# A change to a kernel

A Trainium2 kernel in raw Bass. Each change is traced through the code before it is run; then its result is given, and at the end why.

## The inputs

From the reference program:

~~~python
kernel_name = 'mk_gnn_resnorm_d2_gnn_r8_cd8d7b'
~~~

The reference program's inputs, by name, type and shape:

~~~text
x: float32 [1250, 1024]
src: int32 [40000]
dst: int32 [40000]
edge_type_2: int32 [40000]
L0_gnn_ln_weight: float32 [1024]
L0_gnn_W_rel: float32 [2, 1024, 286]
L0_gnn_W_root: float32 [1024, 286]
L0_gnn_conv_bias: float32 [286]
L0_gnn_wo_weight: float32 [286, 1024]
L1_gnn_ln_in_g: float32 [1024]
L1_gnn_ln_in_b: float32 [1024]
L1_gnn_W1: float32 [1024, 512]
L1_gnn_b1: float32 [512]
L1_gnn_W2: float32 [512, 256]
L1_gnn_b2: float32 [256]
L1_gnn_layer_Wa: float32 [3, 256, 256]
L1_gnn_layer_ba: float32 [3, 256]
L1_gnn_layer_Wb: float32 [3, 256, 256]
L1_gnn_layer_bb: float32 [3, 256]
L1_gnn_layer_ng: float32 [3, 256]
L1_gnn_layer_nb: float32 [3, 256]
L1_gnn_Wd1: float32 [256, 512]
L1_gnn_bd1: float32 [512]
L1_gnn_Wd2: float32 [512, 1024]
L1_gnn_bd2: float32 [1024]
L1_gnn_out_g: float32 [1024]
L1_gnn_out_b: float32 [1024]
~~~

## The kernel

This version passes the check below. Parts that the changes do not touch are left out, as marked.

~~~python
from contextlib import ExitStack
import concourse.bass as bass
from concourse import mybir
ALU = mybir.AluOpType
ACT = mybir.ActivationFunctionType
AX = mybir.AxisListType
F32 = mybir.dt.float32
F32R = mybir.dt.float32r
F16 = mybir.dt.float16
BF16 = mybir.dt.bfloat16
I32 = mybir.dt.int32
N, D, E = 1250, 1024, 40000
P = 125
T = N // P
PM = P // 16 * 16
KD = D // 128
R, F = 2, 286
FW = 3 * F
FH = FW // 2
FA = F // 2
YH = 2 * F + 4
FB = [128, 128, F - 256]
J = 4
H = 2
JH = J // H
LOW = 128
G = E // (P * J)
GP = G + 4
W = 12
NW = -(-N // W)
C = T * W
ND = N + 24
# ... lines 33 to 41 stand in the diff
def graph_kernel(nc, x, src, dst, typ, ln_w, w_rel, w_root, conv_b, wo, g_in, b_in, w1, b1, w2, b2,
                 wa, ba, wb, bb, ng, nb, wd1, bd1, wd2, bd2, g_out, b_out, out):
    with ExitStack() as ctx:
# ... lines 45 to 47 left out
        def size(shape, dt):
            n = 2 if dt in (F16, BF16) else 4
            for k in shape[1:]:
                n *= k
            return -(-n // 32) * 32
        def stack(base, items):
            got = []
            for name, shape, dt in items:
                got.append(at(base, name, shape, dt))
                base += size(shape, dt)
            return got, base
        (adj, ident, eps0, epsc, xt, seln, bign, rs0, zero, rc), base = stack(top[0], [
            ("adj", [P, R, T, ND], F32R), ("ident", [128, 128], F32), ("eps0", [P, 1], F32),
            ("epsc", [P, 1], F32), ("xt", [P, D], F32), ("seln", [1, 2], I32), ("bign", [1, 2], I32), ("rs0", [P, 1], F32), ("zero", [P, 1], F32), ("rc", [P, 2, 2], F32)])
# ... lines 62 to 85 stand in the diff
            ("ybuf", [P, 5, F], F32), ("yT", [128, 3, P], F32), ("tails", [P, 64], F32), ("mv", [P, T, 4], F32),
# ... lines 87 to 92 stand in the diff
        adj1_end = top[0] + size([P, R, T, ND], F32)
        (w1_s, w2_s, xh, hT, r1T), end3 = stack(adj1, [
            ("w1_s", [128, KD, H1], F32), ("w2_s", [128, K1, HB], F32), ("xh", [P, 2, D], F32),
            ("hT", [128, KD, 2 * P], F32), ("r1T", [128, K1, 2 * P], F32)])
        (rT, wd1_s, wd2_s, nb_b, wb_s), end = stack(adj1, [
            ("rT", [128, K2, N], F32), ("wd1_s", [128, K2, H1], F32), ("wd2_s", [128, K1, D], F32),
            ("nb_b", [P, L, HB], F32), ("wb_s", [128, K2, HB], F32)])
        z_base = max(end, end3)
        (zT,), end = stack(z_base, [("zT", [128, K2, N], F32)])
        assert end <= adj1_end, (end, adj1_end)
        adj_x = at(top[0], "adj_x", [P, R, T, ND], F32)
# ... lines 104 to 113 left out
        (w5, junk), end = stack(y_base + size([P, T, HB], F32) + size([128, K2, HB], F32) + size([128, K1, 2 * P], F32), [
            ("w5", [P, 2, D], F32), ("junk", [P, D], F32)])
        assert end <= end4
        (dT_odd,), end = stack(y_base + size([P, T, HB], F32) + size([128, K2, HB], F32), [("dT_odd", [128, K1, 2 * P], F32)])
# ... lines 118 to 124 left out
        pb = ctx.enter_context(nc.psum_tensor("banks", [128, 8, 512], F32))
        def sem(name):
            return ctx.enter_context(nc.semaphore(name))
        def tiled(a):
            return a.rearrange("(t p) d -> t p d", p=P)
        def column(a):
            return a.rearrange("(k p) -> p k", p=128)
# ... lines 132 to 138 stand in the diff
        w1_in = [sem(f"w1_in{f}") for f in range(K1)]
        iotas, adj_zero, small_set = sem("iotas"), sem("adj_zero"), sem("small_set")
        prep, edges_ready, edges_ps, codes_ready = (sem("prep"), sem("edges_ready"), sem("edges_ps"),
# ... lines 142 to 148 stand in the diff
                                                    sem("s_counts_mm"), sem("s_added"))
        adj_done = sem("adj_done")
        agg_mm, root_b, cnt_max, cnt_rcp, rel0_added, pre_elu, neg_part, elu_parts, elu_done = (
            sem(n) for n in ("agg_mm", "root_b", "cnt_max", "cnt_rcp", "rel0_added", "pre_elu",
                             "neg_part", "elu_parts", "elu_done"))
        adj_sum, adj_self, yT_ps, yT_copied, wo_mm, res_done, res_stats, res_mv = (
            sem(n) for n in ("adj_sum", "adj_self", "yT_ps", "yT_copied", "wo_mm", "res_done",
                             "res_stats", "res_mv"))
        ln1_sd, ln1_rstd, ln1_shift, x1_ready, x1_stats, x1_mv, ln2_sd, ln2_rstd, ln2_shift = (
            sem(n) for n in ("ln1_sd", "ln1_rstd", "ln1_shift", "x1_ready", "x1_stats", "x1_mv",
                             "ln2_sd", "ln2_rstd", "ln2_shift"))
        xh_ready, xhT_ps, hT_lo, hT_hi, r1_mm, r1_done, h_mm, h_done = (
            sem(n) for n in ("xh_ready", "xhT_ps", "hT_lo", "hT_hi", "r1_mm", "r1_done", "h_mm",
                             "h_done"))
        z_mm, z_lo, z_hi, wa_mm, r_lo, r_hi, wb_mm, z_b, z_stats, z_mv, z_sd, z_rstd = (
# ... lines 164 to 167 left out
        y_split, ones_set, crowd, big_ready, wide_set = (sem("y_split"), sem("ones_set"), sem("crowd"), sem("big_ready"),
# ... lines 169 to 172 left out
        o_gain, o_res, f_sq, f_mv, f_sd, f_rstd, f_shift, f_done, xo_done = (
            sem(n) for n in ("o_gain", "o_res", "f_sq", "f_mv", "f_sd", "f_rstd", "f_shift", "f_done",
                             "xo_done"))
        tails_set = sem("tails_set")
        half_done, out_half = sem("half_done"), sem("out_half")
        out_done = [sem(f"out_done{u}") for u in range(2)]
        def window(b, q):
            return pb[0:P, b, q * R * C:(q + 1) * R * C].rearrange("p (r b w) -> p r b w", r=R, w=W)
        def wait_apart(eng, s, value):
            eng.wait_ge(s, 1)
# ... lines 183 to 205 stand in the diff
            sp.wait_ge(proj_mm, 1 + 2 * T)
            sp.dma_start(cb_b[:], spread(conv_b)).then_inc(cb_in, 16)
            sp.dma_start(wo_s[:, 0:2, :], wo[0:256].rearrange("(k p) d -> p k d", p=128)).then_inc(wo_in, 16)
            for q in range(2):
                sp.dma_start(wo_s[32 * q:32 * q + FB[2], 2, q * 512:(q + 1) * 512],
                             wo[256:F, q * 512:(q + 1) * 512]).then_inc(wo_in, 16)
            vectors = ((g_c, g_in), (b_c, b_in), (b1_c, b1), (bd1_c, bd1))
# ... lines 213 to 225 left out
            for f in range(K1):
                cols = slice(f * 128, (f + 1) * 128)
# ... lines 228 to 254 left out
            for t in range(T - 1):
                sp.wait_ge(f_done, t + 1)
                for rows in row_parts:
                    sp.dma_start(out_t[t][rows], ot[rows, t % 2]).then_inc(out_done[t % 2], 16)
            sp.wait_ge(f_done, T)
            for rows in row_parts:
                sp.dma_start(out_t[T - 1][rows, 512:D], ot[rows, (T - 1) % 2, 512:D]).then_inc(out_done[(T - 1) % 2], 16)
# ... lines 262 to 264 left out
        @block.gpsimd
        def _(pool):
            pool.iota(iota_r[:], [[1, 128]], base=0, channel_multiplier=0,
# ... lines 268 to 283 stand in the diff
                    pool.wait_ge(xhT_ps, 2 * t - 2)
                pool.tensor_scalar(xh[:, t % 2], x1(t), small2[:, 2, t:t + 1], small2[:, 3, t:t + 1],
                                   ALU.mult, ALU.add).then_inc(xh_ready, 1)
            def low_part(t, made):
                pool.wait_ge(hi_done, made)
                pool.tensor_tensor(h_lo[:, t], h[:, t], h_hi[:, t], ALU.subtract).then_inc(lo_done, 1)
            def with_bd2(t):
                pool.wait_ge(xh_ready, t + 1)
                pool.tensor_tensor(x1(t), x1(t), bd2_b[:], ALU.add).then_inc(xb_done, 1)
# ... lines 293 to 311 left out
            for t in range(T):
                if t >= 2:
                    pool.wait_ge(o_res, t - 1)
                pool.tensor_tensor(x_bo[:, t % 2], x1(t), bo_b[:], ALU.add).then_inc(xo_done, 1)
        @block.scalar
# ... lines 317 to 364 stand in the diff
                act.activation(ybuf[:, 3], ybuf[:, 0], ACT.Relu).then_inc(elu_parts, 1)
            def turned(t):
                act.wait_ge(yT_ps, t + 1)
                act.wait_ge(wo_mm, 1 + 2 * t)
                act.copy(yT[:, 0:2].rearrange("p k n -> p (k n)"), pb[:, 4, 0:2 * P])
                act.copy(yT[0:64, 2], pb[0:64, 4, 2 * P:3 * P]).then_inc(yT_copied, 1)
            def first_sd(t):
                act.wait_ge(res_mv, t + 1)
                act.activation(small2[:, 0, t:t + 1], mv[:, t, 1:2], ACT.Sqrt, bias=epsc[:, 0:1]).then_inc(ln1_sd, 1)
            def first_norm(t):
                act.wait_ge(ln1_shift, t + 1)
                act.activation(x1(t), x1(t), ACT.Identity, scale=small2[:, 0, t:t + 1],
                               bias=small2[:, 1, t:t + 1]).then_inc(x1_ready, 1)
# ... lines 378 to 380 left out
            def weigh_first(c):
                act.wait_ge(r1_mm, 1 + c * K1)
                act.wait_ge(xhT_ps, c * 4 + 1)
                for i in range(4):
                    ins = act.activation(hT[:, i, 0:P], pb[:, 0, i * P:(i + 1) * P], ACT.Identity,
                                         scale=g_c[:, i:i + 1], bias=b_c[:, i:i + 1])
# ... lines 387 to 459 left out
            def relus(c, blocks):
                for f in blocks:
# ... lines 462 to 464 left out
                    act.activation((dT, dT_odd)[c % 2][:, f], pb[:, f % 2, 0:2 * P], ACT.Relu,
                                   bias=bd1_c[:, f:f + 1]).then_inc(d1_done, 1)
            def deviation(t, m, mean, squares, done):
                u = t % 2
                act.wait_ge(mean, t + 1)
                act.activation(junk[:], s5[:, u], ACT.Square, bias=mv5[:, u, m + 1:m + 2],
                               accum_out=sd5[:, u, m + 1:m + 2]).then_inc(squares, 1)
                act.wait_ge(squares, t + 1)
                act.activation(sd5[:, u, m:m + 1], sd5[:, u, m + 1:m + 2], ACT.Sqrt, bias=epsc[:, 0:1],
                               scale=1.0 / D).then_inc(done, 1)
# ... lines 475 to 478 left out
            def last_norm(t):
# ... lines 480 to 482 left out
                act.activation(ot[:, t % 2], s5[:, t % 2], ACT.Identity, scale=rs5[:, t % 2, 1:2],
                               bias=rs5[:, t % 2, 2:3]).then_inc(f_done, 1)
# ... lines 485 to 527 left out
            act.activation(ot[:, u, 0:512], s5[:, u, 0:512], ACT.Identity, scale=rs5[:, u, 1:2],
                           bias=rs5[:, u, 2:3]).then_inc(half_done, 1)
            act.wait_ge(half_done, 1)
            for rows in row_parts:
                act.dma_start(out_t[t][rows, 0:512], ot[rows, u, 0:512]).then_inc(out_half, 16)
        @block.tensor
# ... lines 534 to 590 stand in the diff
                    pe.transpose(pb[:, 4, i * P:(i + 1) * P], ybuf[:, 4, i * 128:(i + 1) * 128], ident[0:P, 0:P])
                pe.transpose(pb[0:64, 4, 2 * P:3 * P], tails[:], ident[0:P, 0:P]).then_inc(yT_ps, 1)
            def project(t):
# ... lines 594 to 600 left out
                for q in range(2):
                    rows = slice(32 * q, 32 * q + FB[2])
# ... lines 603 to 638 left out
            def relations(kind, a):
                for t in range(T):
# ... lines 641 to 643 left out
                    for s in range(T):
# ... lines 645 to 648 left out
                        for r in range(R):
# ... lines 650 to 653 left out
                            ins = pe.matmul(pb[0:P, b + r, w0:w0 + F], mine, y_lo[:, s, r * F:(r + 1) * F].bitcast(kind),
                                            start=False, stop=(s == T - 1))
                    ins.then_inc(agg_mm, 1)
                    if t == 1:
# ... lines 658 to 668 stand in the diff
                relations(F32, adj_x)
            with pe.Else():
                pe.wait_ge(adj_done, 1)
                relations(F32R, adj)
# ... lines 673 to 685 left out
            def aggregate(s):
# ... lines 687 to 693 left out
                with pe.Else():
                    for s_last, c, f, part in passes(s):
                        c0, n = CH[c]
# ... lines 697 to 701 left out
            def first(i, c):
                c0, n = CH[c]
# ... lines 704 to 808 left out
            for c in range(1, T // 2):
                last = c + 1 == T // 2
# ... lines 811 to 818 left out
                decode_2(c, 1, 0)
                if c + 2 < T // 2:
                    turn_h(c + 2)
# ... lines 822 to 879 stand in the diff
                    "p q (o j) -> p q o j", o=1).broadcast_to([P, H, n, JH])
            def both(a, n):
                return a[:].rearrange("p (o n) j -> p o n j", o=1).broadcast_to([P, H, n, JH])
            def lows(g, b):
                return dve.tensor_tensor(oh_low[:, b], both(iota_l, LOW), spread_out(edge[:, 0], g, LOW), ALU.is_equal)
            def codes(g, b, code):
                return dve.tensor_tensor(oh_code[:, b], both(iota_c, R * C), spread_out(code, g, R * C), ALU.is_equal)
            for g in range(2):
                lows(g, g)
                codes(g, g, edge[:, 1]).then_inc(onehots, 1)
            crowds = [0]
            def sift(ins):
                ins.then_inc(crowd, 1)
# ... lines 893 to 968 stand in the diff
                dve.wait_ge(cb_in, 16)
                dve.wait_ge(y_copied, 1 + T)
                dve.memset(tails[:], 0.0).then_inc(tails_set, 1)
# ... lines 972 to 975 left out
            def relations(t, b, adj):
                dve.tensor_tensor(sums, y_root[:, t], cb_b[:], ALU.add).then_inc(root_b, 1)
# ... lines 978 to 989 left out
                cols = slice(t * P, (t + 1) * P)
                dve.tensor_tensor(adj[:, 0, :, cols], adj[:, 0, :, cols], adj[:, 1, :, cols], ALU.add).then_inc(adj_sum, 1)
# ... lines 992 to 994 left out
                dve.scalar_tensor_tensor(elu[:, 0:256], exps[:, 0:256], -1.0, above[:, 0:256], ALU.add, ALU.add)
                dve.scalar_tensor_tensor(tails[:].rearrange("p (q n) -> p q n", q=2)[:, :, 0:FB[2]], twice(exps), -1.0,
                                         twice(above), ALU.add, ALU.add).then_inc(elu_done, 1)
                dve.wait_ge(adj_sum, t + 1)
# ... lines 999 to 1005 stand in the diff
                dve.bn_stats(st2[:, 0], x1(t)[:, 0:512])
                dve.bn_stats(st2[:, 1], x1(t)[:, 512:D]).then_inc(res_stats, 1)
# ... lines 1008 to 1010 left out
            def shift(t, m, r, sd, rstd, done):
                dve.wait_ge(sd, t + 1)
                dve.reciprocal(small2[:, r, t:t + 1], small2[:, r, t:t + 1]).then_inc(rstd, 1)
                dve.wait_ge(rstd, t + 1)
# ... lines 1015 to 1041 left out
            def aggregated(adj):
                for t in range(T):
                    relations(t, t % 2, adj)
                    last = t == T - 1
# ... lines 1046 to 1085 left out
            def row(a, i):
                return a[:, bass.ds(i, 1)].rearrange("p o d -> p (o d)")
# ... lines 1088 to 1189 left out
~~~

## The check

Each version is built for the chip and then run in the instruction-level simulator with its race detector on. The run must end, and the outputs must be finite and agree with the reference within bounds. A version can fail by a data race, a semaphore race, a deadlock, NaN or inf, wrong values, a read of memory that it has not written, or a refusal by the build. The simulator fills memory that was never written with NaN and refuses most reads of bytes that still belong to an earlier tile.

## Change 1, to the kernel above

~~~diff
--- before.py
+++ after.py
@@ -33,9 +33,9 @@
 H1, HB, L = 512, 256, 3
 K1, K2 = H1 // 128, HB // 128
 SPAN = 16
-FAR = 4096
-ROUND = 1.5 * 2 ** 23
-UG = G // T
+ROUND = 1.5 * 2 ** 18
+UG = KD + 1
+QK = 4
 CH = [(0, 250), (250, 500), (750, 500)]
 LAG = 3
 EPS0, EPS = 1e-6, 1e-5
@@ -62,24 +62,25 @@
         y_base = base
         (y_hi, y_lo, y_root), base = stack(base, [
             ("y_hi", [P, T, YH], F32R), ("y_lo", [P, T, 2 * F], F32R), ("y_root", [P, T, F], F32)])
-        rows = [(n, [G, J * P], d) for n, d in (
-            ("src_i", I32), ("dst_i", I32), ("typ_i", I32), ("e_low", F32), ("e_code", F32),
-            ("e_base", F32), ("e_far", F32), ("e_rel", F32))]
-        (src_i, dst_i, typ_i, e_low, e_code, e_base, e_far, e_rel, e_blk, gmin, iota_r, gaps), end = stack(
-            y_base, rows + [("e_blk", [G, J * P], F32), ("gmin", [G, H + 1], F32), ("iota_r", [128, 128], F32), ("gaps", [1, 2, 160], F32)])
-        assert end <= base - size([P, 1], F32) - size([P, T, F], F32) and end > y_base
+        lo_base = y_base + size([P, T, YH], F32R)
+        (junk1,), end = stack(lo_base + 8 * 4 * 2 * F, [("junk1", [P, D], F32)])
+        assert end <= base - size([P, T, F], F32)
+        (src_i, dst_i, typ_i, e_code, e_mark, bounds, lnw8, iota_r), end = stack(base - size([P, T, F], F32), [
+            (n, [G, J * P], d) for n, d in (("src_i", I32), ("dst_i", I32), ("typ_i", I32), ("e_code", F32), ("e_mark", F32))] + [
+            ("bounds", [G, 2 * H], F32), ("lnw8", [KD, 128], F32), ("iota_r", [128, 128], F32)])
+        assert end <= base
+        (e_low, e_blk, gaps, ends), end = stack(lo_base + 4 * 4 * 2 * F, [
+            ("e_low", [G, J * P], F32), ("e_blk", [G, J * P], F32), ("gaps", [1, 480], F32), ("ends", [1, 2, H * G], F32)])
+        assert end <= lo_base + 8 * 4 * 2 * F
         p1 = base
-        (w_all, xn, xnT, oh_low, oh_code, iota_c, iota_l, iota_i, edge, farE, codeF, lnw,
-         mini, small1, signs), end1 = stack(p1, [
+        (w_all, xn, xnT, oh_low, oh_code, iota_c, iota_l, iota_i, edge, farC, codeF, lnw,
+         mini, miniF, small1, signs), end1 = stack(p1, [
              ("w_all", [128, KD, FW], F32), ("xn", [P, D], F32), ("xnT", [128, KD, P], F32),
              ("oh_low", [P, 2, H, LOW, JH], BF16), ("oh_code", [P, 2, H, R * C, JH], BF16),
              ("iota_c", [P, R * C, JH], F16), ("iota_l", [P, LOW, JH], F16), ("iota_i", [128, 1], F32),
-             ("edge", [P, 2, GP, J], F16), ("farE", [P, 2, GP, J], F32),
+             ("edge", [P, 2, GP, J], F16), ("farC", [P, GP, J], F32),
              ("codeF", [P, GP, J], F16), ("lnw", [128, KD], F32),
-             ("mini", [1, GP * H], I32), ("small1", [P, 8], F32), ("signs", [1, 8], F32)])
-        xn_base = p1 + size([128, KD, FW], F32)
-        (codeS, maskS), end = stack(xn_base, [("codeS", [P, GP, J], F32), ("maskS", [P, 2, GP, J], F32)])
-        assert end <= xn_base + size([P, D], F32)
+             ("mini", [1, GP * H], I32), ("miniF", [1, GP * H], F32), ("small1", [P, 8], F32), ("signs", [1, 8], F32)])
         root_base = p1 - size([P, T, F], F32)
         (x1_rest, x1_first, wo_s, cb_b, ybuf, yT, tails, mv, small2, st2, b2_b, g_c, b_c, b1_c, ba_c, bd1_c), end2 = stack(root_base, [
             ("x1_rest", [P, 3, D], F32), ("x1_first", [P, 6, D], F32), ("wo_s", [128, 3, D], F32), ("cb_b", [P, F], F32),
@@ -87,6 +88,8 @@
             ("small2", [P, 4, T + 2], F32), ("st2", [P, 2, 6], F32),
             ("b2_b", [P, HB], F32), ("g_c", [128, KD], F32), ("b_c", [128, KD], F32),
             ("b1_c", [128, K1], F32), ("ba_c", [128, K2], F32), ("bd1_c", [128, K1], F32)])
+        def x_of(v):
+            return (xt, xn)[v]
         def x1(t):
             return x1_first[:, t] if t < 6 else x1_rest[:, t - 6] if t < 9 else xt[:]
         adj1 = top[0] + size([P, T, ND], F32)
@@ -132,7 +135,13 @@
         def spread(a):
             return a.rearrange("(o d) -> o d", o=1).broadcast_to([P, a.shape[0]])
         x_t, out_t = tiled(x), tiled(out)
-        lnw_in, consts_in, edges_in, x_in, w_in = sem("lnw_in"), sem("consts_in"), sem("edges_in"), sem("x_in"), sem("w_in")
+        lnw_in, consts_in, x_in = sem("lnw_in"), sem("consts_in"), sem("x_in")
+        src_in, dst_in, typ_in = sem("src_in"), sem("dst_in"), sem("typ_in")
+        x_even, x_odd = sem("x_even"), sem("x_odd")
+        xs_in = (x_even, x_odd)
+        w_in = [sem(f"w_in{q}") for q in range(QK)]
+        lnw_ps, lnw_set, lows_ready, far_copied, ends_set, far_ready = (
+            sem("lnw_ps"), sem("lnw_set"), sem("lows_ready"), sem("far_copied"), sem("ends_set"), sem("far_ready"))
         cb_in = sem("cb_in")
         wo_in, w2_in, wab_in, wd_in, rows_in, fin_in = (sem("wo_in"), sem("w2_in"), sem("wab_in"),
                                                         sem("wd_in"), sem("rows_in"), sem("fin_in"))
@@ -142,7 +151,7 @@
                                                     sem("codes_ready"))
         onehots, counts_mm, first_added, counts_free = (sem("onehots"), sem("counts_mm"), sem("first_added"),
                                                         sem("counts_free"))
-        xn_sq, xn_sd, xn_rstd, xn_ready = sem("xn_sq"), sem("xn_sd"), sem("xn_rstd"), sem("xn_ready")
+        xn_sq, xn_sd, xn_rstd = sem("xn_sq"), sem("xn_sd"), sem("xn_rstd")
         xnT_ps, xnT_copied, proj_mm, y_copied = (sem("xnT_ps"), sem("xnT_copied"), sem("proj_mm"),
                                                  sem("y_copied"))
         s_codes, s_onehots, s_counts_mm, s_added = (sem("s_codes"), sem("s_onehots"),
@@ -183,23 +192,36 @@
             eng.wait_ge(s, value)
         block = ctx.enter_context(nc.Block())
         row_parts = (slice(0, PM), slice(PM, P))
+        def load_w(eng, q):
+            ks = slice(q * KD // QK, (q + 1) * KD // QK)
+            part = slice(ks.start * 128, ks.stop * 128)
+            eng.dma_start(w_all[:, ks, 0:F], w_root[part].rearrange("(k p) f -> p k f", p=128)).then_inc(w_in[q], 16)
+            for r in range(R):
+                eng.dma_start(w_all[:, ks, (r + 1) * F:(r + 2) * F],
+                              w_rel[r, part].rearrange("(k p) f -> p k f", p=128)).then_inc(w_in[q], 16)
+        def zeros(n):
+            return zero[:, 0:1].broadcast_to([P, n])
         @block.sync
         def _(sp):
-            for a, d in ((src_i, src), (dst_i, dst), (typ_i, typ)):
-                sp.dma_start(a[:], d.rearrange("(g e) -> g e", g=G)).then_inc(edges_in, 16)
-            for rows in row_parts:
-                sp.dma_start(xt[rows], x_t[0][rows]).then_inc(x_in, 16)
-            with nc.allow_non_contiguous_dma(reason="vectors onto the partitions, 4 bytes each"):
-                sp.dma_start(lnw[:], column(ln_w)).then_inc(lnw_in, 16)
-            sp.dma_start(w_all[:, :, 0:F], w_root.rearrange("(k p) f -> p k f", p=128)).then_inc(w_in, 16)
-            for r in range(R):
-                sp.dma_start(w_all[:, :, (r + 1) * F:(r + 2) * F],
-                             w_rel[r].rearrange("(k p) f -> p k f", p=128)).then_inc(w_in, 16)
-            with sp.Fori(1, T) as t:
-                sp.wait_ge(xn_ready, t)
+            def load_x(t, v):
                 for rows in row_parts:
-                    sp.dma_start(xt[rows], x_t[bass.ds(t, 1), rows].rearrange("o p d -> (o p) d")).then_inc(x_in, 16)
-            sp.wait_ge(xn_ready, T)
+                    sp.dma_start(x_of(v)[rows], x_t[t][rows]).then_inc(xs_in[v], 16)
+            load_x(0, 0)
+            sp.dma_start(lnw8[:], ln_w.rearrange("(k p) -> k p", p=128)).then_inc(lnw_in, 16)
+            load_w(sp, 1)
+            for a, d, done in ((dst_i, dst, dst_in), (src_i, src, src_in), (typ_i, typ, typ_in)):
+                sp.dma_start(a[:], d.rearrange("(g e) -> g e", g=G)).then_inc(done, 16)
+            load_w(sp, 2)
+            load_w(sp, 3)
+            load_x(1, 1)
+            with sp.Fori(0, T // 2 - 1) as i:
+                for v in range(2):
+                    sp.wait_ge(xnT_ps, i * 4 + 2 * v + 2)
+                    sp.wait_ge(xn_sq, i * 2 + v + 1)
+                    for rows in row_parts:
+                        sp.dma_start(x_of(v)[rows], x_t[bass.ds(i * 2 + v + 2, 1), rows].rearrange("o p d -> (o p) d")).then_inc(xs_in[v], 16)
+            sp.wait_ge(xnT_ps, 2 * T - 2)
+            sp.wait_ge(xn_sq, T - 1)
             for rows in row_parts:
                 sp.dma_start(xt[rows], x_t[0][rows]).then_inc(x_in, 16)
             sp.wait_ge(adj_done, 1)
@@ -268,16 +290,17 @@
                       allow_small_or_imprecise_dtypes=True).then_inc(iotas, 1)
             pool.iota(iota_i[:], [[0, 1]], base=0, channel_multiplier=1,
                       allow_small_or_imprecise_dtypes=True).then_inc(iotas, 1)
-            pool.iota(iota_l[:], [[1, LOW], [0, JH]], base=0, channel_multiplier=0,
+            pool.iota(iota_c[:], [[16, R], [1, T], [32, W], [0, JH]], base=0, channel_multiplier=0,
                       allow_small_or_imprecise_dtypes=True).then_inc(iotas, 1)
-            pool.iota(iota_c[:], [[1, R * C], [0, JH]], base=0, channel_multiplier=0,
-                      allow_small_or_imprecise_dtypes=True).then_inc(iotas, 1)
-            pool.wait_ge(small_set, 4)
-            for b in range(T):
+            pool.wait_ge(small_set, 3)
+            for r, b in [(1, b) for b in range(5, T)] + [(0, 8), (0, 9)]:
                 for q in range(4):
                     cols = slice(q * (ND // 4), ND if q == 3 else (q + 1) * (ND // 4))
-                    ins = pool.tensor_copy(adj[:, 0, b, cols], zero[:, 0:1].broadcast_to([P, cols.stop - cols.start]))
+                    ins = pool.tensor_copy(adj[:, r, b, cols], zeros(cols.stop - cols.start))
             ins.then_inc(adj_zero, 1)
+            for c0 in (0, YH - 2):
+                pool.tensor_scalar(y_hi[:, :, c0:c0 + 2], zero[:, 0:1].rearrange("p (a b) -> p a b", a=1).broadcast_to([P, T, 2]),
+                                   1.0, None, ALU.add).then_inc(ones_set, 1)
             def second_norm(t):
                 pool.wait_ge(ln2_shift, t + 1)
                 if t >= 2:
@@ -317,48 +340,74 @@
         def _(act):
             for s in (xnT_copied, y_copied, hT_lo, r1_done, d1_done):
                 act.sem_inc(s, 1)
-            act.wait_ge(small_set, 4)
-            act.activation(adj[:, 1].rearrange("p b d -> p (b d)"),
-                           zero[:, 0:1].broadcast_to([P, T * ND]), ACT.Copy).then_inc(adj_zero, 1)
-            def root_norm(t):
-                act.wait_ge(x_in, (t + 1) * 32)
-                act.activation(xn[:], xt[:], ACT.Square, accum_out=small1[:, 0:1]).then_inc(xn_sq, 1)
+            load_w(act, 0)
+            def filled(b):
+                return act.activation(adj[:, 0, b], zeros(ND), ACT.Copy)
+            def squares(t, v):
+                act.wait_ge(xs_in[v], (t // 2 + 1) * 32 if isinstance(t, int) else t)
+                act.activation(junk1[:], x_of(v)[:], ACT.Square, accum_out=small1[:, v:v + 1]).then_inc(xn_sq, 1)
+            def root_of(t, v):
                 act.wait_ge(xn_sq, t + 1)
-                act.activation(small1[:, 1:2], small1[:, 0:1], ACT.Sqrt, bias=eps0[:, 0:1],
+                act.activation(small1[:, 2 + v:3 + v], small1[:, v:v + 1], ACT.Sqrt, bias=eps0[:, 0:1],
                                scale=1.0 / D).then_inc(xn_sd, 1)
-                act.wait_ge(xn_rstd, t + 1)
-                act.activation(xn[:], xt[:], ACT.Copy, scale=small1[:, 2:3]).then_inc(xn_ready, 1)
             def weigh(q):
                 for i in range(4):
                     k = 4 * q + i
                     ins = act.activation(xnT[:, k], pb[:, 6 + q, i * P:(i + 1) * P], ACT.Copy,
                                          scale=lnw[:, k:k + 1])
                 ins.then_inc(xnT_copied, 1)
-            def tile_of_1(t, v, last):
+            def evacuate(t, v):
+                wait_apart(act, proj_mm, 1 + t * 2 + 2)
+                act.wait_ge(xn_rstd, t + 1)
+                root, hi = y_root[:, bass.ds(t, 1)], y_hi[:, bass.ds(t, 1)]
+                root, hi = root.rearrange("p o f -> p (o f)"), hi.rearrange("p o f -> p (o f)")
+                rstd = small1[:, 4 + v:5 + v]
+                act.activation(root, pb[0:P, 2 + 2 * v, 0:F], ACT.Copy, scale=rstd)
+                act.activation(hi[:, 2:2 + FA], pb[0:P, 2 + 2 * v, F:FH], ACT.Copy, scale=rstd)
+                act.activation(hi[:, 2 + FA:2 + 2 * F], pb[0:P, 3 + 2 * v, 0:FH], ACT.Copy, scale=rstd).then_inc(y_copied, 1)
+            def tile_of_1(t, v, uses, last):
                 act.wait_ge(xnT_ps, t * 2 + 2)
                 act.wait_ge(proj_mm, 1 + t * 2)
                 weigh(1)
                 if not last:
-                    root_norm(t + 1)
+                    act.wait_ge(xs_in[1 - v], uses)
+                    act.activation(junk1[:], x_of(1 - v)[:], ACT.Square,
+                                   accum_out=small1[:, 1 - v:2 - v]).then_inc(xn_sq, 1)
+                    act.wait_ge(xn_rstd, t)
+                    root_of(t + 1, 1 - v)
                     act.wait_ge(xnT_ps, t * 2 + 3)
                     act.wait_ge(proj_mm, 1 + t * 2 + 1)
                     weigh(0)
-                wait_apart(act, proj_mm, 1 + t * 2 + 2)
-                root, hi = y_root[:, bass.ds(t, 1)], y_hi[:, bass.ds(t, 1)]
-                root, hi = root.rearrange("p o f -> p (o f)"), hi.rearrange("p o f -> p (o f)")
-                act.copy(root, pb[0:P, 2 + 2 * v, 0:F])
-                act.copy(hi[:, 2:2 + FA], pb[0:P, 2 + 2 * v, F:FH])
-                act.copy(hi[:, 2 + FA:2 + 2 * F], pb[0:P, 3 + 2 * v, 0:FH]).then_inc(y_copied, 1)
-            root_norm(0)
-            act.wait_ge(lnw_in, 16)
+                evacuate(t, v)
+            act.wait_ge(small_set, 1)
+            act.activation(small1[:, 6:7], eps0[:, 0:1], ACT.Sqrt)
+            act.wait_ge(small_set, 3)
+            filled(0)
+            act.wait_ge(lnw_ps, 1)
+            act.copy(lnw[:], pb[:, 4, 480:480 + KD]).then_inc(lnw_set, 1)
+            act.wait_ge(lnw_set, 1)
             act.wait_ge(xnT_ps, 1)
             weigh(0)
+            act.wait_ge(xnT_ps, 2)
+            weigh(1)
+            squares(0, 0)
+            root_of(0, 0)
+            for b in range(1, 8):
+                ins = filled(b)
+            ins.then_inc(adj_zero, 1)
+            act.wait_ge(xnT_ps, 3)
+            act.wait_ge(proj_mm, 1 + 1)
+            weigh(0)
+            act.wait_ge(edges_ps, 1)
+            act.copy(farC[:, 0:G], pb[0:P, 1, 0:J * G].rearrange("p (j g) -> p g j", j=J)).then_inc(far_copied, 1)
+            squares(1, 1)
+            root_of(1, 1)
             act.wait_ge(codes_ready, 1)
+            evacuate(0, 0)
             with act.Fori(0, T // 2 - 1) as i:
-                for v in range(2):
-                    tile_of_1(i * 2 + v, v, False)
-            tile_of_1(T - 2, 0, False)
-            tile_of_1(T - 1, 1, True)
+                tile_of_1(i * 2 + 1, 1, i * 32 + 64, False)
+                tile_of_1(i * 2 + 2, 0, i * 32 + 64, False)
+            tile_of_1(T - 1, 1, None, True)
             def elu_parts_of(t):
                 act.wait_ge(neg_part, t + 1)
                 act.activation(ybuf[:, 2], ybuf[:, 1], ACT.Exp)
@@ -534,57 +583,81 @@
         def _(pe):
             for s in (proj_mm, wo_mm, r1_mm, h_mm, d1_mm, d2_mm,):
                 pe.sem_inc(s, 1)
-            pe.wait_ge(small_set, 5)
-            pe.wait_ge(edges_ready, 1)
-            for f, a in enumerate((e_low, e_code, e_base, e_far)):
+            def turn_edges(f, a):
                 for j in range(J):
-                    pe.transpose(pb[0:P, f, j * G:(j + 1) * G], a[:, j * P:(j + 1) * P], ident[0:G, 0:G])
-            for i in range(H + 1):
-                ins = pe.transpose(pb[0:1, 4, i * 128:i * 128 + G], gmin[:, i:i + 1], ident[0:G, 0:G])
-            ins.then_inc(edges_ps, 1)
+                    ins = pe.transpose(pb[0:P, f, j * G:(j + 1) * G], a[:, j * P:(j + 1) * P], ident[0:G, 0:G])
+                return ins
             def count(b):
                 for q in range(H):
                     for j in range(JH):
                         ins = pe.matmul(pb[:, b, q * R * C:(q + 1) * R * C], oh_low[:, b, q, :, j],
                                         oh_code[:, b, q, :, j], start=(j == 0), stop=(j == JH - 1))
                 return ins
-            def turn(q):
+            def turn(q, v):
                 for i in range(4):
                     k = 4 * q + i
-                    ins = pe.transpose(pb[:, 6 + q, i * P:(i + 1) * P], xn[:, k * 128:(k + 1) * 128], ident[0:P, 0:P])
+                    ins = pe.transpose(pb[:, 6 + q, i * P:(i + 1) * P], x_of(v)[:, k * 128:(k + 1) * 128], ident[0:P, 0:P])
                 ins.then_inc(xnT_ps, 1)
-            def tile_of_1(t, v, last):
-                for u in range(UG):
-                    pe.wait_ge(onehots, t * UG + u + 1)
-                    pe.wait_ge(counts_free, t * UG + u + 1)
-                    count(u % 2).then_inc(counts_mm, 1)
+            def products(u, v):
+                for n in range(2):
+                    ins = pe.matmul(pb[0:P, 2 + 2 * v + n, 0:FH], xnT[:, u], w_all[:, u, n * FH:(n + 1) * FH],
+                                    start=(u == 0), stop=(u == KD - 1))
+                if u in (3, KD - 1):
+                    ins.then_inc(proj_mm, 1)
+            def tile_of_1(t, v, g0, odd, rows, uses):
+                def row(r):
+                    pe.wait_ge(onehots, g0 + r + 1)
+                    pe.wait_ge(counts_free, g0 + r + 1)
+                    count((odd + r) % 2).then_inc(counts_mm, 1)
+                extra = rows - KD
+                for u in range(KD):
+                    row(u if u <= 4 else u + extra)
                     if u == 0:
                         pe.wait_ge(xnT_copied, 1 + t * 2)
-                        turn(1)
+                        turn(1, v)
                         pe.wait_ge(xnT_copied, 1 + t * 2 + 1)
                         pe.wait_ge(y_split, t + 1)
                     if u == 4:
                         pe.wait_ge(xnT_copied, 1 + t * 2 + 2)
-                        if not last:
-                            pe.wait_ge(xn_ready, t + 2)
-                            turn(0)
-                    for n in range(2):
-                        ins = pe.matmul(pb[0:P, 2 + 2 * v + n, 0:FH], xnT[:, u], w_all[:, u, n * FH:(n + 1) * FH],
-                                        start=(u == 0), stop=(u == KD - 1))
-                    if u in (3, KD - 1):
-                        ins.then_inc(proj_mm, 1)
-            pe.wait_ge(xn_ready, 1)
-            turn(0)
+                        if uses is not None:
+                            pe.wait_ge(xs_in[1 - v], uses)
+                            turn(0, 1 - v)
+                        if extra:
+                            row(5)
+                    products(u, v)
+            pe.wait_ge(small_set, 4)
+            pe.wait_ge(lnw_in, 16)
+            pe.transpose(pb[:, 4, 480:480 + KD], lnw8[:], ident[0:KD, 0:KD]).then_inc(lnw_ps, 1)
+            pe.wait_ge(xs_in[0], 32)
+            turn(0, 0)
+            turn(1, 0)
+            for u in range(KD):
+                if u == 0:
+                    pe.wait_ge(xnT_copied, 1 + 1)
+                if u == 4:
+                    pe.wait_ge(xnT_copied, 1 + 2)
+                if u % 2 == 0:
+                    pe.wait_ge(w_in[u // 2], 48)
+                if u == 6:
+                    pe.wait_ge(lows_ready, 1)
+                    turn_edges(0, e_low)
+                if u == KD - 1:
+                    pe.wait_ge(xs_in[1], 32)
+                    turn(0, 1)
+                    pe.wait_ge(edges_ready, 1)
+                    turn_edges(1, e_code)
+                    for i in range(2 * H):
+                        ins = pe.transpose(pb[0:1, i // H, (J + i % H) * G:(J + i % H + 1) * G], bounds[:, i:i + 1], ident[0:G, 0:G])
+                    ins.then_inc(edges_ps, 1)
+                products(u, 0)
             pe.wait_ge(codes_ready, 1)
-            pe.wait_ge(ones_set, 2)
-            pe.wait_ge(w_in, 48)
+            pe.wait_ge(far_copied, 1)
+            with pe.Fori(0, T // 2 - 1) as i:
+                tile_of_1(i * 2 + 1, 1, i * (2 * UG), 0, UG, i * 32 + 64)
+                tile_of_1(i * 2 + 2, 0, i * (2 * UG) + UG, UG % 2, UG, i * 32 + 64)
             pe.wait_ge(big_ready, 1)
             big = pe.value_load(bign[0:1, 0:1], min_val=0, max_val=1)
-            with pe.Fori(0, T // 2 - 1) as i:
-                for v in range(2):
-                    tile_of_1(i * 2 + v, v, False)
-            tile_of_1(T - 2, 0, False)
-            tile_of_1(T - 1, 1, True)
+            tile_of_1(T - 1, 1, (T - 2) * UG, 0, G - (T - 2) * UG, None)
             def turn_elu(t):
                 pe.wait_ge(elu_done, t + 1)
                 for i in range(2):
@@ -658,11 +731,13 @@
                         pe.wait_ge(wo_in, 48)
                     if t > 0:
                         project(t - 1)
+            pe.wait_ge(ones_set, 2)
             pe.wait_ge(y_split, 1 + T)
             with pe.If(big > 0):
+                pe.wait_ge(far_ready, 1)
                 far = pe.value_load(seln[0:1, 0:1], min_val=0, max_val=1)
                 with pe.If(far > 0):
-                    with pe.Fori(0, NW * G) as i:
+                    with pe.Fori(0, (NW - 1) * G) as i:
                         pe.wait_ge(s_onehots, i + 1)
                         count(0).then_inc(s_counts_mm, 1)
                 pe.wait_ge(adj_done, 1)
@@ -822,58 +897,53 @@
                 decode_2(c, 1, 1)
         @block.vector
         def _(dve):
-            for s in (hT_hi, h_done, z_b, y_split, y_split):
+            for s in (hT_hi, h_done, z_b, y_split, y_split, counts_free, counts_free):
                 dve.sem_inc(s, 1)
             dve.memset(eps0[:], EPS0).then_inc(small_set, 1)
             dve.memset(epsc[:], EPS).then_inc(small_set, 1)
             dve.memset(zero[:], 0.0).then_inc(small_set, 1)
-            dve.memset(mini[:], 0).then_inc(small_set, 1)
-            dve.wait_ge(iotas, 4)
+            dve.memset(mini[:], 0)
+            dve.memset(edge[:], 0.0)
+            dve.memset(farC[:], 0.0).then_inc(prep, 1)
+            dve.wait_ge(iotas, 2)
             dve.tensor_scalar(ident[:], iota_r[:], iota_i[:, 0:1], None, ALU.is_equal).then_inc(small_set, 1)
-            steps = [0]
+            dve.tensor_copy(iota_l[:], iota_r[0:P].rearrange("p (n o) -> p n o", o=1).broadcast_to([P, LOW, JH]))
+            dve.wait_ge(small_set, 4)
+            for b in range(5):
+                ins = dve.tensor_copy(adj[:, 1, b], zeros(ND))
+            ins.then_inc(adj_zero, 1)
+            dve.wait_ge(iotas, 3)
+            dve.tensor_scalar(iota_c[:], iota_c[:], 1.0 / 32, None, ALU.mult)
+            steps = [1]
             def step(ins):
                 ins.then_inc(prep, 1)
                 steps[0] += 1
                 dve.wait_ge(prep, steps[0])
-            dve.wait_ge(edges_in, 48)
-            dve.tensor_copy(e_low[:], src_i[:])
-            dve.tensor_copy(e_base[:], typ_i[:])
-            step(dve.tensor_copy(e_far[:], dst_i[:]))
-            step(dve.tensor_reduce(gmin[:, 0:H], e_far[:].rearrange("g (q e) -> g q e", q=H), AX.X, ALU.min))
+            def halves(a):
+                return a[:].rearrange("g (q e) -> g q e", q=H)
+            dve.wait_ge(dst_in, 16)
+            dve.tensor_reduce(bounds[:, 0:H], halves(dst_i), AX.X, ALU.min)
+            dve.wait_ge(src_in, 16)
+            step(dve.tensor_scalar(e_blk[:], src_i[:], -float(P // 2), 1.0 / (32 * P), ALU.add, ALU.mult))
+            step(dve.tensor_scalar(e_blk[:], e_blk[:], ROUND, None, ALU.add))
+            step(dve.tensor_scalar(e_blk[:], e_blk[:], -ROUND, None, ALU.add))
+            dve.scalar_tensor_tensor(e_low[:], e_blk[:], -float(32 * P), src_i[:], ALU.mult, ALU.add).then_inc(lows_ready, 1)
+            dve.wait_ge(typ_in, 16)
+            step(dve.scalar_tensor_tensor(e_mark[:], typ_i[:], 0.5, e_blk[:], ALU.mult, ALU.add))
             for q in range(H):
                 part = slice(q * JH * P, (q + 1) * JH * P)
-                dve.tensor_scalar(e_rel[:, part], e_far[:, part], gmin[:, q:q + 1], None, ALU.subtract)
-            step(dve.tensor_scalar(e_blk[:], e_low[:], -float(P // 2), 1.0 / P, ALU.add, ALU.mult))
-            step(dve.tensor_scalar(e_blk[:], e_blk[:], ROUND, None, ALU.add))
-            step(dve.tensor_scalar(e_blk[:], e_blk[:], -ROUND, None, ALU.add))
-            dve.scalar_tensor_tensor(e_low[:], e_blk[:], -float(P), e_low[:], ALU.mult, ALU.add)
-            step(dve.tensor_scalar(e_base[:], e_base[:], float(C), None, ALU.mult))
-            step(dve.scalar_tensor_tensor(e_base[:], e_blk[:], float(W), e_base[:], ALU.mult, ALU.add))
-            step(dve.tensor_scalar(e_blk[:], e_rel[:], float(W), None, ALU.is_ge))
-            dve.tensor_reduce(gmin[:, H:H + 1], e_blk[:], AX.X, ALU.max)
-            dve.scalar_tensor_tensor(e_far[:], e_blk[:], -float(FAR), e_far[:], ALU.mult, ALU.add)
-            step(dve.scalar_tensor_tensor(e_rel[:], e_blk[:], float(FAR), e_rel[:], ALU.mult, ALU.add))
-            dve.tensor_scalar(e_far[:], e_far[:], float(FAR), None, ALU.add)
-            dve.tensor_tensor(e_code[:], e_rel[:], e_base[:], ALU.add).then_inc(edges_ready, 1)
+                dve.scalar_tensor_tensor(e_code[:, part], dst_i[:, part], bounds[:, q:q + 1], e_mark[:, part],
+                                         ALU.subtract, ALU.add)
+            dve.tensor_reduce(bounds[:, H:2 * H], halves(dst_i), AX.X, ALU.max).then_inc(edges_ready, 1)
             dve.wait_ge(xn_sd, 1)
-            dve.reciprocal(small1[:, 2:3], small1[:, 1:2]).then_inc(xn_rstd, 1)
-            dve.memset(edge[:], 0.0)
-            dve.memset(farE[:], 0.0).then_inc(prep, 1)
-            steps[0] += 1
-            dve.wait_ge(prep, steps[0])
+            dve.reciprocal(small1[:, 4:5], small1[:, 2:3]).then_inc(xn_rstd, 1)
             dve.wait_ge(edges_ps, 1)
-            for f in range(4):
-                dve.tensor_copy((edge, farE)[f // 2][:, f % 2, 0:G],
-                                pb[0:P, f, 0:J * G].rearrange("p (j g) -> p g j", j=J))
+            for f in range(2):
+                dve.tensor_copy(edge[:, f, 0:G], pb[0:P, f, 0:J * G].rearrange("p (j g) -> p g j", j=J))
             dve.tensor_copy(mini[:].rearrange("o (g q) -> o q g", q=H)[:, :, 0:G],
-                            pb[0:1, 4, 0:H * 128].rearrange("o (q g) -> o q g", q=H)[:, :, 0:G])
-            for c0 in (0, YH - 2):
-                dve.tensor_scalar(y_hi[:, :, c0:c0 + 2], zero[:, 0:1].rearrange("p (a b) -> p a b", a=1).broadcast_to([P, T, 2]),
-                                  1.0, None, ALU.add).then_inc(ones_set, 1)
-            step(dve.tensor_reduce(small1[0:1, 4:5], pb[0:1, 4, H * 128:H * 128 + G], AX.X, ALU.max))
-            dve.tensor_copy(seln[0:1, 0:1], small1[0:1, 4:5]).then_inc(codes_ready, 1)
-            for _i in range(2):
-                dve.memset(small1[:, 5 + _i:6 + _i], 0.0).then_inc(counts_free, 1)
+                            pb[0:1, 0, J * G:(J + H) * G].rearrange("o (q g) -> o q g", q=H))
+            dve.tensor_copy(ends[:].rearrange("o f (g q) -> o f q g", q=H),
+                            pb[0:1, 0:2, J * G:(J + H) * G].rearrange("o f (q g) -> o f q g", q=H)).then_inc(codes_ready, 1)
             dve.wait_ge(codes_ready, 1)
             def spread_out(a, g, n):
                 return a[:, bass.ds(g, 1)].rearrange("p o (q j) -> p (o q) j", q=H).rearrange(
@@ -893,76 +963,78 @@
                 crowds[0] += 1
                 dve.wait_ge(crowd, crowds[0])
             NG = G * H
-            sift(dve.tensor_tensor(gaps[0:1, 0, 0:NG - 1], mini[0:1, 1:NG], mini[0:1, 0:NG - 1], ALU.subtract))
-            sift(dve.tensor_tensor(gaps[0:1, 1, 0:NG - SPAN], mini[0:1, SPAN:NG], mini[0:1, 0:NG - SPAN], ALU.subtract))
-            dve.tensor_reduce(signs[0:1, 0:1], gaps[0:1, 0, 0:NG - 1], AX.X, ALU.min)
-            sift(dve.tensor_reduce(signs[0:1, 1:2], gaps[0:1, 1, 0:NG - SPAN], AX.X, ALU.min))
-            dve.tensor_scalar(signs[0:1, 2:3], signs[0:1, 0:1], 0.0, None, ALU.is_lt)
-            sift(dve.tensor_scalar(signs[0:1, 3:4], signs[0:1, 1:2], float(W), None, ALU.is_lt))
-            sift(dve.tensor_tensor(signs[0:1, 2:3], signs[0:1, 2:3], signs[0:1, 3:4], ALU.max))
-            dve.tensor_tensor(bign[0:1, 0:1], signs[0:1, 2:3], small1[0:1, 4:5], ALU.max).then_inc(big_ready, 1)
-            dve.wait_ge(adj_zero, 2)
+            NS = NG - SPAN
+            low_end, high_end = ends[0:1, 0], ends[0:1, 1]
+            dve.tensor_tensor(gaps[0:1, 0:NG - 1], ends[0:1, 0, 1:NG], ends[0:1, 0, 0:NG - 1], ALU.subtract)
+            dve.scalar_tensor_tensor(gaps[0:1, NG:NG + NS], ends[0:1, 0, SPAN:NG], -float(W), ends[0:1, 0, 0:NS], ALU.add, ALU.subtract)
+            dve.memset(gaps[0:1, NG - 1:NG], 0.0)
+            sift(dve.scalar_tensor_tensor(gaps[0:1, NG + NS:2 * NG + NS], low_end, float(W - 1), high_end, ALU.add, ALU.subtract))
+            sift(dve.tensor_reduce(signs[0:1, 0:1], gaps[0:1, 0:2 * NG + NS], AX.X, ALU.min))
+            dve.tensor_reduce(signs[0:1, 1:2], gaps[0:1, NG + NS:2 * NG + NS], AX.X, ALU.min)
+            dve.tensor_scalar(bign[0:1, 0:1], signs[0:1, 0:1], 0.0, None, ALU.is_lt).then_inc(big_ready, 1)
+            dve.wait_ge(adj_zero, 3)
             def bases(g):
                 return nc.values_load_multi_w_load_instructions(
-                    mini[0:1, bass.ds(g * H, H)], engines=[mybir.EngineType.DVE], min_val=0, max_val=N - 1,
+                    mini[0:1, bass.ds(g * H, H)], engines=[mybir.EngineType.DVE], min_val=0, max_val=N,
                     skip_runtime_bounds_check_because="the least dst of a half row, and every dst is a node")[1]
             def low_part(t, v):
                 dve.wait_ge(y_copied, 1 + t + 1)
                 hi, lo = y_hi[:, bass.ds(t, 1)], y_lo[:, bass.ds(t, 1)]
                 hi, lo = hi.rearrange("p o f -> p (o f)"), lo.rearrange("p o f -> p (o f)")
-                dve.tensor_tensor(lo[:, 0:FA], pb[0:P, 2 + 2 * v, F:FH], hi[:, 2:2 + FA], ALU.subtract)
-                dve.tensor_tensor(lo[:, FA:2 * F], pb[0:P, 3 + 2 * v, 0:FH], hi[:, 2 + FA:2 + 2 * F],
-                                  ALU.subtract).then_inc(y_split, 1)
-            def tile_of_1(t, v, last, adj):
-                base = bases(t * UG)
-                for u in range(UG):
-                    if u == 2 and not last:
-                        dve.wait_ge(xn_sd, t + 2)
-                        dve.reciprocal(small1[:, 2:3], small1[:, 1:2]).then_inc(xn_rstd, 1)
-                    if u == 3 and v >= 0:
-                        low_part(t - 1, v)
-                    g = t * UG + u
+                rstd = small1[:, 4 + v:5 + v]
+                dve.scalar_tensor_tensor(lo[:, 0:FA], pb[0:P, 2 + 2 * v, F:FH], rstd, hi[:, 2:2 + FA], ALU.mult, ALU.subtract)
+                dve.scalar_tensor_tensor(lo[:, FA:2 * F], pb[0:P, 3 + 2 * v, 0:FH], rstd, hi[:, 2 + FA:2 + 2 * F],
+                                         ALU.mult, ALU.subtract).then_inc(y_split, 1)
+            def tile_of_1(t, v, g0, odd, rows, adj):
+                base = bases(g0)
+                for u in range(rows):
+                    if u == 3:
+                        low_part(t - 1, 1 - v)
+                    if u == 5:
+                        dve.wait_ge(xn_sd, t + 1)
+                        dve.reciprocal(small1[:, 4 + v:5 + v], small1[:, 2 + v:3 + v]).then_inc(xn_rstd, 1)
+                    g, b = g0 + u, (odd + u) % 2
                     dve.wait_ge(counts_mm, g + 1)
                     dve.wait_ge(counts_free, g + 2)
                     place = adj[:, :, :, bass.ds(base[0], W)]
-                    dve.tensor_tensor(place, place, window(u % 2, 0), ALU.add).then_inc(first_added, 1)
-                    lows(g + 2, u % 2)
+                    dve.tensor_tensor(place, place, window(b, 0), ALU.add).then_inc(first_added, 1)
+                    lows(g + 2, b)
                     dve.wait_ge(first_added, g + 1)
                     place = adj[:, :, :, bass.ds(base[1], W)]
-                    dve.tensor_tensor(place, place, window(u % 2, 1), ALU.add).then_inc(counts_free, 1)
-                    codes(g + 2, u % 2, edge[:, 1]).then_inc(onehots, 1)
-                    if u + 1 < UG:
+                    dve.tensor_tensor(place, place, window(b, 1), ALU.add).then_inc(counts_free, 1)
+                    codes(g + 2, b, edge[:, 1]).then_inc(onehots, 1)
+                    if u + 1 < rows:
                         base = bases(g + 1)
             def counted(adj):
-                tile_of_1(0, -1, False, adj)
                 with dve.Fori(0, T // 2 - 1) as i:
-                    for v in range(2):
-                        tile_of_1(i * 2 + v + 1, v, False, adj)
-                tile_of_1(T - 1, 0, True, adj)
+                    tile_of_1(i * 2 + 1, 1, i * (2 * UG), 0, UG, adj)
+                    tile_of_1(i * 2 + 2, 0, i * (2 * UG) + UG, UG % 2, UG, adj)
+                tile_of_1(T - 1, 1, (T - 2) * UG, 0, G - (T - 2) * UG, adj)
             def far_counted():
                 dve.wait_ge(counts_free, G + 2)
                 dve.wait_ge(onehots, G + 2)
+                dve.tensor_scalar(seln[0:1, 0:1], signs[0:1, 1:2], 0.0, None, ALU.is_lt).then_inc(far_ready, 1)
+                dve.tensor_copy(miniF[:], mini[:]).then_inc(far_ready, 1)
+                dve.wait_ge(far_ready, 2)
                 far = dve.value_load(seln[0:1, 0:1], min_val=0, max_val=1)
                 with dve.If(far > 0):
-                    dist = farE[:, 1]
-                    with dve.Fori(0, NW) as w:
-                        dve.tensor_scalar(maskS[:, 0], dist, 0.0, float(FAR), ALU.is_lt, ALU.mult)
-                        dve.tensor_scalar(maskS[:, 1], dist, float(W), float(FAR), ALU.is_ge, ALU.mult)
-                        dve.tensor_tensor(codeS[:], dist, farE[:, 0], ALU.add).then_inc(s_codes, 1)
-                        dve.wait_ge(s_codes, w * 4 + 1)
-                        dve.tensor_tensor(codeS[:], codeS[:], maskS[:, 0], ALU.add).then_inc(s_codes, 1)
-                        dve.wait_ge(s_codes, w * 4 + 2)
-                        dve.tensor_tensor(codeF[:], codeS[:], maskS[:, 1], ALU.add).then_inc(s_codes, 1)
-                        dve.tensor_scalar(dist, dist, -float(W), None, ALU.add).then_inc(s_codes, 1)
+                    dve.wait_ge(far_copied, 1)
+                    with dve.Fori(1, NW) as w:
+                        dve.tensor_scalar(farC[:], farC[:], -float(W), None, ALU.add).then_inc(s_codes, 1)
+                        dve.tensor_scalar(miniF[:], miniF[:], float(W), float(N), ALU.add, ALU.min).then_inc(s_codes, 1)
+                        dve.wait_ge(s_codes, w * 4 - 2)
+                        dve.tensor_copy(codeF[:], farC[:]).then_inc(s_codes, 1)
+                        dve.tensor_copy(mini[:], miniF[:]).then_inc(s_codes, 1)
                         with dve.Fori(0, G) as g:
-                            dve.wait_ge(s_codes, w * 4 + 4)
+                            dve.wait_ge(s_codes, w * 4)
                             lows(g, 0)
                             codes(g, 0, codeF).then_inc(s_onehots, 1)
-                            dve.wait_ge(s_counts_mm, w * G + g + 1)
-                            place = adj_x[:, :, :, bass.ds(w * W, W)]
+                            dve.wait_ge(s_counts_mm, w * G - G + g + 1)
+                            base = bases(g)
                             for q in range(H):
+                                place = adj_x[:, :, :, bass.ds(base[q], W)]
                                 dve.tensor_tensor(place, place, window(0, q), ALU.add).then_inc(s_added, 1)
-                                dve.wait_ge(s_added, (w * G + g) * H + q + 1)
+                                dve.wait_ge(s_added, (w * G - G + g) * H + q + 1)
             def after_counts():
                 dve.memset(small1[:, 7:8], 0.0).then_inc(adj_done, 1)
                 low_part(T - 1, 1)
@@ -999,7 +1071,7 @@
                 dve.tensor_tensor(adj[:, 0, t, cols], adj[:, 0, t, cols], ident[0:P, 0:P], ALU.add).then_inc(adj_self, 1)
             def residual(t):
                 dve.wait_ge(wo_mm, 1 + 2 * (t + 1))
-                dve.wait_ge(x_in, 32 * (T + t + 1))
+                dve.wait_ge(x_in, 32 * (t + 1))
                 dve.scalar_tensor_tensor(x1(t), xt[:], 2.0, pb[0:P, 5:7].rearrange("p a b -> p (a b)"),
                                          ALU.mult, ALU.add).then_inc(res_done, 1)
                 dve.wait_ge(res_done, t + 1)
~~~

### Trace

1. Hunks in order.
- Constants: `ROUND` 1.5·2^18, `UG` 9, `QK` 4; G = 80, PM = 112, FA = 143, FH = 429.
- Layout: `junk1`, `e_low`, `e_blk`, `gaps`, `ends` inside `y_lo`; edge rows, `bounds`, `lnw8`, `iota_r` inside `y_root`; `farC`, `miniF` new.
- `x_of(v)`: `xt`/`xn` as two x slots.
- Semaphores: `xs_in`, `w_in[q]`, `lnw_ps`, `lnw_set`, `lows_ready`, `far_copied`, `far_ready`; `xn_ready` removed.
- Sync: new load order and x loop.
- GpSimd: `iota_c` pattern, part of the `adj` zeroing, ones of `y_hi`.
- Scalar: `filled`, `squares`, `root_of`, `evacuate` with `rstd`.
- Tensor: `lnw8` transpose into bank 4, edge transposes into banks 0 and 1, tile 0 peeled.
- Tensor: `ones_set`, `far_ready` waits, far loop (NW−1)·G.
- Vector: new prologue, `counts_free` preset to 2.
- Vector: `gaps`, `low_part`, `tile_of_1`, `far_counted`.
- `residual`: `x_in` at 32(t+1).

2. Layout. A `y_lo` tile is 2288 B. `e_low`, `e_blk` (2016 each), `gaps` 1920, `ends` 1280 take 7232 B from offset 9152, ending at 16384 ≤ 18304. `junk1` runs 18304 to 22400 ≤ 22880. In `y_root` (11456 B): 5·2016 + 32 + 512 + 512 = 11136. `gaps` needs 2·160 + 144 = 464 ≤ 480 columns. The asserts hold.

3. Overlays. `junk1` covers `y_lo` tiles 8 and 9. The last square (tile 9) is issued in Scalar's `tile_of_1(8)` before `evacuate(8)`; `low_part(8)` waits `y_copied` 10, which that evacuate gives, and Scalar has itself waited `xn_sq` 10 in `root_of`. Ordered. `y_root` tile 0 covers `src_i`: `act.wait_ge(codes_ready, 1)` precedes `evacuate(0, 0)`, and `codes_ready` follows `edges_ps`, which follows `edges_ready`. `e_code` and `bounds` are read by transposes before `edges_ps`; `iota_r` by Vector before `step` waits. `gaps`/`ends` lie in `y_lo` tiles 5 to 7, written much later by Vector itself.

4. Banks 0 and 1, readers. Vector's last copy reads `pb[0:1, 0:2, 320:480]`, so bank 1, quadrant 0. Scalar reads `pb[0:P, 1, 0:320]` into `farC` after only `act.wait_ge(edges_ps, 1)`. Vector's reads of bank 1 (`f = 1`, and `ends`) also wait only `dve.wait_ge(edges_ps, 1)` and `xn_sd` 1. Does anything order the two? Scalar's wait on `codes_ready` comes after the copy. Vector's wait on `far_copied` lies inside `dve.If(far > 0)`, far later. Scalar's earlier waits (`xnT_ps` 3, `proj_mm` 2) come from Tensor before `edges_ps`. No line orders Scalar's read of bank 1 against Vector's reads of the same bank and bytes. The Trainium skill, "PSUM — Partial Sum Buffer", states that two engines on one bank × quadrant collide, reads against reads included, and that colliding readers get wrong data. In the version before, Vector alone read banks 0 to 4 here. This is an unordered bank conflict, both engines released by the same increment.

5. `farC` first write. `dve.memset(farC[:], 0.0).then_inc(prep, 1)`; Scalar overwrites `farC[:, 0:G]`. Vector's first `step` waits `prep` 2, then increments `edges_ready`; Tensor waits on it and gives `edges_ps`; Scalar waits on that. The chain closes it.

6. Vector prologue neighbours. `tensor_reduce(bounds[:, 0:H], ...)` has no increment of its own, but three `step` waits follow on the in-order queue before `e_code` reads it as pointer scalar. `e_mark` is under a `step`. `iota_l` and the scaled `iota_c` are written before the same steps and read by `lows`/`codes` afterwards. `e_blk` is read by `e_low` after its step. In the `gaps` block the `sift` covers the three earlier writes; columns 0..158, 159, 160..303, 304..463 are all written before the reduce. `signs[1:2]` is read in `far_counted` after waits on later Vector increments (`counts_free` 82). `mini` is memset, then copied into after the `prep` steps; `codes_ready` guards `bases`.

7. Scalar prologue. `small1[:, 6:7]` is written from `eps0` after `small_set` 1 and not read in printed lines. `lnw` from bank 4 columns 480..487 after `lnw_ps`; `lnw_set` guards `weigh`. Bank 4 is next written by `products(0, 1)` of tile 1, after `xnT_copied` waits that follow that copy. `squares(1, 1)` writes `junk1` again after `root_of(0, 0)` waited `xn_sq` 1. In the loop, the square for tile t+1 follows `root_of(t)`, which waited `xn_sq` t+1.

8. `small1` slots. Tile 1 on Scalar (v = 1): square into column 0; its last reader is `root_of(0, 0)`, with increment `xn_sd` 1. Scalar waited `xn_rstd` 1 in `evacuate(0, 0)`, which Vector gave after `xn_sd` 1. Tile 2: column 1, reader `root_of(1, 1)`, closed by `xn_rstd` 2 in `evacuate(1)`. `root_of(t+1)` overwrites column 2+(1−v), read by reciprocal t−1, which gives `xn_rstd` t; the wait is there. Vector's reciprocal for t writes column 4+v, read by `evacuate(t−2)` and `low_part(t−2)`. Vector waited `y_copied` t+1 at u = 3; `low_part(t−2)` precedes increments of `first_added` that Vector waits on. Closed.

9. x slots. Trip i = 0, v = 0: waits `xnT_ps` 2, `xn_sq` 1, loads tile 2; v = 1: 4 and 2, tile 3. Tensor's increments: 1, 2 for tile 0; 3, 4 for tile 1; tile t ends at 2t+2. Last trip i = 3: tiles 8, 9 after 14 and 16. The final reload waits 18 and 9, tile 8's readers. `uses` is 64 for tile 2 and tile 3, 160 for tiles 8 and 9. Each load follows readers who waited the previous multiple of 32, so no wait can be met by a later load. Each `w_in[q]` gets 3·16 = 48.

10. Counts. Rows: 8·9 = 72, last tile 8 rows, total 80. With `extra` 1 the order is 0..4, 5, then 6..8. `odd` gives bank (odd+r)%2, equal to g%2 for g0 = 18i, 18i+9 and 72. `counts_free` ends at 82 = G+2. Row 0 and row 1 overwrite banks 0 and 1 after `codes_ready` and `far_copied`. `adj_zero`: GpSimd, Scalar, Vector give 3, covering r = 0 tiles 0..9 and r = 1 tiles 0..9. `small_set` 4 is the `ident` increment; `iotas` totals 3.

11. Cycles. Tile 1: Tensor u = 0 needs `xnT_copied` 3, 4, both from Scalar's prologue; `y_split` 2 is preset. At u = 4 it needs 5, which needs `xnT_ps` 4 and `proj_mm` 3, both earlier. Vector u = 3 needs `evacuate(0, 0)`, needing `proj_mm` 3 and `codes_ready`. Vector u = 5 needs `xn_sd` t+1, given a tile earlier. `evacuate(t)` needs Vector's u = 5, needing row 4, issued before the products finish. No cycle. Does `products(0, v)` of tile t overwrite banks still read by `low_part(t−2)`? `y_split` t+1 is 2 + (t−1) parts, up to `low_part(t−2)`; ordered.

12. Values. Blocks are rounded in units of 1/32; code = dst − min + typ/2 + blk/32, against (16r + b + 32w)/32: equal, exact in fp16 below 32. The order of `iota_c` (r, b, w) matches `window`. `e_low` = src − 125·blk. The remaining `x_in` loads are left out; 32(t+1) agrees with the removal of T·32 earlier increments.

13. Weighing. Space, counts, cycles and arithmetic close. One pair stays open on every schedule: Scalar's `farC` copy and Vector's `edge`/`ends` copies read bank 1 with no order between them, before the count loop starts. The forecast is a PSUM bank conflict reported as a race; the doubt is whether the detector reports two readers.

Verdict before the run: it fails with a data race (chance of passing: 35 in 100).

### Result

The version failed with a data race.

~~~text
PsumBankConflict: PSUM bank conflict (core 0): Activation READ(banks) and the earlier DVE READ(banks) both use PSUM bank 1, partitions 0-31, and nothing orders them: the earlier instruction is DVE instruction #28 and engine Activation is only synchronized with DVE instructions through #23.
Prior Instruction I-3793 : DVE TensorCopy out=[dt.float32@ends_74_set:[[320, 1], [160, 2], [1, 2], [2, 80]]] in=[dt.float32@banks_set+320:[[4096, 1], [512, 2], [1, 160]]]  update:S[codes_ready]++1
Current Instruction I-534 : ACT TensorCopy wait:S[edges_ps]>=1 out=[dt.float32@farC_84_set:[[336, 125], [1, 320]]] in=[dt.float32@banks_set+512:[[4096, 125], [1, 80], [80, 4]]]  update:S[far_copied]++1
~~~

## Trying a fix

Step 4 found this: the Activation read is the copy into `farC` (I-534); the earlier DVE read is the `ends` copy (#28), which gives `codes_ready`. Both touch bank 1, partitions 0-31. Vector needs a wait on `far_copied` before its bank copies, covering `edge` too.

~~~diff
--- before.py
+++ after.py
@@ -939,4 +939,5 @@
             dve.reciprocal(small1[:, 4:5], small1[:, 2:3]).then_inc(xn_rstd, 1)
             dve.wait_ge(edges_ps, 1)
+            dve.wait_ge(far_copied, 1)
             for f in range(2):
                 dve.tensor_copy(edge[:, f, 0:G], pb[0:P, f, 0:J * G].rearrange("p (j g) -> p g j", j=J))
~~~

Scalar's bank 1 read now completes before any Vector read of banks 0 and 1. The new wait closes no cycle: before the `farC` copy, Scalar needs only `small_set`, transposes, products, `xn_sq` and `edges_ps`, and Tensor reaches `edges_ps` without `codes_ready`. `far_copied` still totals one, so the later waits hold. The remaining risk is a fault in the count loop or the far path that the early stop hid. Chance of passing: 80 in 100.

The patched version passed the check.

The run confirms that the patched version passes; it was not run on a chip. The wait cures the fault. It also holds back the bank 0 `edge` and `mini` copies, whose bank Scalar does not read here, so that overlap is given up; the wait could follow those copies instead, if the `f = 1` copy, which reads bank 1 and now stands before the `mini` copy, were moved behind the wait as well. The forecast's "Scalar needs only" is too narrow: `squares(0, 0)` also waits on `xs_in[v]`, and `weigh(0)` follows a wait on `lnw_set`, which Scalar gives itself. Neither needs the Vector copies, so there is still no cycle.

## Why change 1 failed

The rule that decides the case is from the Trainium skill, "PSUM — Partial Sum Buffer": two engines must be kept apart by bank × quadrant, reads against reads and disjoint columns included. Before the change Vector alone read these edge transposes, in its own queue order. On a chip the same page reports status 1004 and wrong data for colliding readers when the reads overlap (not run).

The trace in hindsight. Step 4 decided it. Its words "the same bank and bytes" fit the `f = 1` copy; the reported `ends` copy reads columns 320..479, disjoint from Scalar's. Step 6 miscounts: four `step` waits, not three, follow `tensor_reduce(bounds[:, 0:H], ...)` before `e_code` is computed, and its conclusion stands. Step 12 rested on left-out `x_in` loads. The first result settles step 13's doubt: the detector reports two readers. No second fault showed in the patched version.

To carry over. When a change moves one PSUM read to another engine, list every engine that touches that bank × quadrant and find a semaphore between them; a common wait on the matmul or transpose does not order two readers, even on disjoint columns.
